# A change to a kernel

A Trainium2 kernel in raw Bass. Each change is traced through the code before it is run; then its result is given, and at the end why.

## The inputs

From the reference program:

~~~python
kernel_name = 'mk_perceiver_d2_seqx_r8_9b854c'
~~~

The reference program's inputs, by name, type and shape:

~~~text
x: float32 [128, 32, 128]
ctx_1024: float32 [128, 257, 128]
mask_1x1xSxS2_fk0: float32 [1, 1, 32, 257]
mask_BxS2_bk0: bool [128, 257]
L0_attn_w_qkv: float32 [128, 3072]
L0_attn_w_out: float32 [1024, 128]
L0_attn_b_out: float32 [128]
L0_ffn_ln1_weight: float32 [128]
L0_ffn_ln1_bias: float32 [128]
L0_ffn_ln2_weight: float32 [128]
L0_ffn_ln2_bias: float32 [128]
L0_ffn_qkv_weight: float32 [192, 128]
L0_ffn_proj_weight: float32 [128, 128]
L0_ffn_router_weight: float32 [128, 8]
L0_ffn_moe_w1: float32 [8, 128, 256]
L0_ffn_moe_w2: float32 [8, 256, 128]
L1_xattn_Wq: float32 [128, 128]
L1_xattn_Wk: float32 [128, 128]
L1_xattn_Wv: float32 [128, 128]
L1_xattn_Wo: float32 [128, 128]
L1_attn_norm_w: float32 [128]
L1_attn_Wq: float32 [128, 1024]
L1_attn_Wkv: float32 [128, 1024]
L1_attn_Wout: float32 [512, 128]
L1_attn_q_gamma: float32 [16, 64]
L1_attn_k_gamma: float32 [8, 64]
L1_ffn_w1s: float32 [128, 512]
L1_ffn_w2s: float32 [128, 512]
L1_ffn_w3s: float32 [512, 128]
L1_ffn_W1: float32 [8, 128, 512]
L1_ffn_W2: float32 [8, 128, 512]
L1_ffn_W3: float32 [8, 512, 128]
L1_ffn_Wg: float32 [128, 8]
~~~

## The kernel

This version passes the check below. Parts that the changes do not touch are left out, as marked.

~~~python
from contextlib import ExitStack
import numpy as np
import concourse.bass as bass
from concourse import mybir
ALU = mybir.AluOpType
ACT = mybir.ActivationFunctionType
F32 = mybir.dt.float32
U8 = mybir.dt.uint8
U32 = mybir.dt.uint32
AX = mybir.AxisListType.X
P = 128
B, S, D = 128, 32, 128
NT = B * S // P
# ... lines 14 to 19 left out
ST = NT + 8
NR = 20
# ... lines 22 to 33 left out
def wait(eng, sem, value):
    if isinstance(value, int) and value <= 0:
        return
    eng.wait_ge(sem, value)
# ... lines 38 to 41 left out
def ts(t, w):
    return bass.ds(t * w, w)
# ... lines 44 to 60 left out
def residual_tile(dve, k, t, add, chain, done, late=1):
# ... lines 62 to 96 left out
def stage_ctx_glu(nc, k, x, ident, ctxN, ctx_last, ahead):
    NC, LAST = 2, J - 1
    JF = NC * P
    with ExitStack() as ctx:
        def sb(name, shape, dt=F32):
            return ctx.enter_context(nc.sbuf_tensor("glu_" + name, shape, dt))
# ... lines 103 to 111 left out
        xT = [sb(f"xT{i}", [P, P]) for i in range(2)]
# ... lines 113 to 115 left out
        pX, pG, pY, pH = k.bank[0], k.bank[5], k.bank[6], k.bank[7]
        pC = k.bank[1:5]
        FIRST = WAYS
        GROUPS = ((0, FIRST), (4, 12), (12, 22), (22, 32))
# ... lines 120 to 140 left out
        added = sem("residual_chain")
# ... lines 142 to 145 left out
        def _(sp):
# ... lines 147 to 152 left out
            def load_x(g):
                lo, hi = GROUPS[g]
# ... lines 155 to 185 left out
            def transpose(t, slot):
                pe.wait_ge(normed, t + 1)
                wait(pe, xt_ready, t)
                pe.transpose(pX[:, 0:P], xn[slot % 2][:, :], k.ident[:, :]).then_inc(turned, 1)
# ... lines 190 to 282 left out
        def _(dve):
            def look(t, slot):
                dve.bn_stats(x_stats[slot][:, :], k.X[:, t, :]).then_inc(stats, 1)
# ... lines 286 to 374 left out
def spread(ap, n):
    return ap.unsqueeze(2).broadcast_to([ap.shape[0], ap.shape[1], n])
def stage_linear_attention(nc, k, w, wo, bo, ahead):
# ... lines 378 to 382 left out
    with ExitStack() as ctx:
        def sb(name, shape, dt=F32):
            return ctx.enter_context(nc.sbuf_tensor("lin_" + name, shape, dt))
# ... lines 386 to 390 left out
        xT = [sb(f"xT{i}", [P, P]) for i in range(2)]
# ... lines 392 to 428 left out
        added = sem("residual_chain")
# ... lines 430 to 440 left out
        def _(pe):
# ... lines 442 to 510 left out
            def body(t, slot, first, last):
# ... lines 512 to 514 left out
                for h in range(2):
                    before = (t, 0) if h else (t - 1, 1)
# ... lines 517 to 546 left out
        def _(act):
# ... lines 548 to 574 left out
            def body(t, slot, first, last):
                if first:
                    x_copy(t, slot)
                for h in range(2):
                    u = unit(t, h)
                    before = (t, 0) if h else (t - 1, 1)
# ... lines 581 to 683 left out
def stage_clamped_attention(nc, k, w_q, w_kv, wo, gam, nw, mask, empty, slots, ahead):
# ... lines 685 to 690 left out
    with ExitStack() as ctx:
        def sb(name, shape, dt=F32):
            return ctx.enter_context(nc.sbuf_tensor("gqa_" + name, shape, dt))
# ... lines 694 to 701 left out
        xT = [sb(f"xT{i}", [P, P]) for i in range(2)]
# ... lines 703 to 732 left out
        added = sem("residual_chain")
# ... lines 734 to 1023 left out
def stage_norm_transpose(nc, k, name, src, rows, wb=None, wr=None, hidden=False):
    with ExitStack() as ctx:
        def sb(nm, shape, dt=F32):
            return ctx.enter_context(nc.sbuf_tensor(f"{name}_{nm}", shape, dt))
        def sem(nm):
            return k.semaphore(f"{name}_{nm}")
        pT, pL = k.bank[0:3], k.bank[3]
# ... lines 1031 to 1058 left out
        def _(dve):
            for t in range(NT):
                dve.tensor_scalar(rows[:, t, 0:D], src[:, t, :], k.MV[:, t, 0:1], rstd[:, t:t + 1],
                                  ALU.subtract, ALU.mult).then_inc(normed, 1)
# ... lines 1063 to 1065 left out
def stage_batch_attention(nc, k, w_q, w_k, w_v, hdiag, cadd):
    G, QH, HD = 4, 4, 8
    W, AT0 = 32, 24
    VB = 2 * AT0 + HD
    SCALE = HD ** -0.5
    with ExitStack() as ctx:
        def sb(name, shape, dt=F32):
            return ctx.enter_context(nc.sbuf_tensor("bat_" + name, shape, dt))
# ... lines 1074 to 1082 left out
        ones = sb("ones_between_zeros", [P, VB])
# ... lines 1084 to 1087 left out
        pS, pT, pO, pF = k.bank[0:4], k.bank[4:6], k.bank[6], k.bank[7]
# ... lines 1089 to 1092 left out
        ones_set, scaled = sem("ones_set"), sem("head_diag_scaled")
        staged, f_made, kept = sem("ln_staged"), sem("qkv_made"), sem("rows_kept")
# ... lines 1095 to 1105 left out
        def _(pe):
# ... lines 1107 to 1137 left out
            def body(s, slot, first, last):
                if first:
                    warm_up(pe, k, pO, 4)
                    pe.wait_ge(ones_set, 4)
# ... lines 1142 to 1160 left out
        def _(act):
# ... lines 1162 to 1174 left out
            def t_copy(s, slot, g):
                act.wait_ge(t_made, G * s + g + 1)
                wait(act, pv_made, s - 1)
                act.activation(pt[slot][g][:, :], pT[g % 2][:, :], ACT.Copy).then_inc(t_copied, 1)
            def keep_row(t):
                act.activation(k.HID[:, t, :], k.X[:, t, :], ACT.Identity, bias=k.SHIFT[:, ts(t, 1)],
                               scale=k.RSTD[:, ts(t, 1)]).then_inc(kept, 1)
            def body(s, slot, first, last):
                if first:
                    act.wait_ge(ones_set, 4)
# ... lines 1185 to 1206 left out
        def _(pool):
# ... lines 1208 to 1210 left out
            def spread_k(s, slot):
                pool.wait_ge(qk_copied, s + 1)
                wait(pool, s_made, G * (s - 1))
                pool.tensor_tensor(kb[slot][:, :, :], qk[slot][:, 1, :].unsqueeze(1).broadcast_to([P, QH, P]),
                                   spread(hscaled[:, :], P), ALU.mult).then_inc(k_spread, 1)
            def shift(s, g):
                pool.wait_ge(s_max, QH * (G * s + g + 1))
                pool.tensor_tensor(sx[g][:, :, :], sx[g][:, :, :], spread(mx[g][:, :], P),
                                   ALU.subtract).then_inc(s_shifted, 1)
            def body(s, slot, first, last):
                if first:
                    stage(s, slot)
                    for i in range(2):
                        pool.memset(va[i][:, :, :], 0.0).then_inc(ones_set, 1)
                    pool.memset(ones[:, :], 0.0).then_inc(ones_set, 1)
                    pool.wait_ge(ones_set, 3)
                    pool.memset(ones[:, AT0:AT0 + HD], 1.0).then_inc(ones_set, 1)
# ... lines 1228 to 1240 left out
        def _(dve):
# ... lines 1242 to 1249 left out
            def o_norm(s, slot):
                dve.wait_ge(pv_made, s + 1)
                dve.reciprocal(rs[slot][:, :], pO[:, RC]).then_inc(recip, 1)
# ... lines 1253 to 1262 left out
def stage_projection(nc, k, w, wb, wr, kept):
# ... lines 1264 to 1266 left out
    with ExitStack() as ctx:
        def sb(name, shape, dt=F32):
            return ctx.enter_context(nc.sbuf_tensor("prj_" + name, shape, dt))
# ... lines 1270 to 1272 left out
        pY, pT, pL = k.bank[0:4], k.bank[4:6], k.bank[6]
# ... lines 1274 to 1313 left out
        def _(act):
# ... lines 1315 to 1317 left out
            def copy(g):
                act.wait_ge(turned, g + 1)
                act.activation(k.LT[:, span(g), :], pT[g % 2][:, :].rearrange("p (t n) -> p t n", n=P), ACT.Identity,
                               bias=wb[:, 1:2], scale=wb[:, 0:1]).then_inc(copied, 1)
# ... lines 1322 to 1327 left out
        def _(dve):
# ... lines 1329 to 1338 left out
            def norm(g):
                dve.wait_ge(rooted, g + 1)
                dve.reciprocal(k.RSTD[:, span(g)], k.SD[:, span(g)]).then_inc(rstd_ready, 1)
                dve.wait_ge(rstd_ready, g + 1)
                wait(dve, turned, g - 1)
                for i, t in enumerate(tiles(g)):
                    dve.tensor_scalar(row(g, i), k.HID[:, t, :], k.MV[:, t, 0:1], k.RSTD[:, t:t + 1],
                                      ALU.subtract, ALU.mult).then_inc(normed, 1)
# ... lines 1347 to 1354 left out
        def _(pool):
            for g in range(NG):
                pool.wait_ge(hid_added, g + 1)
                pool.tensor_tensor(k.X[:, span(g), :], k.X[:, span(g), :], k.HID[:, span(g), :], ALU.add)\
                    .then_inc(summed, 1)
                if g < KEPT:
                    pool.wait_ge(normed, W * g + W)
# ... lines 1362 to 1377 stand in the diff
    SHARE, PLACE = D, D + 1
    with ExitStack() as ctx:
        def sb(name, shape, dt=F32):
            return ctx.enter_context(nc.sbuf_tensor("moe_" + name, shape, dt))
        sems, scope = [], ExitStack()
        def sem(name):
# ... lines 1384 to 1390 stand in the diff
        acc = [sb(f"prefix{i}", [P, NT, E]) for i in range(2)]
        need, full = sb("tokens_of", [P, E]), sb("tiles_compared", [P, E, NR])
        ends = [sb(f"ends{i}", [P, E]) for i in range(2)]
        spot, picks = sb("spot", [P, NR, E]), sb("picked_spot", [P, NR, E])
        spots = [sb(f"slot_float{c}", [P, NR]) for c in range(2)]
        slots = [sb(f"slot{c}", [P, NR], U32) for c in range(2)]
# ... lines 1397 to 1407 stand in the diff
        h_made, gelued, y_made, added, stats = (sem(n) for n in ("h_made", "gelu_done", "y_made", "added", "stats"))
        numbered, slots_known, tiles_known = sem("rows_numbered"), sem("slots_known"), sem("tiles_known")
        scattered = k.semaphore("moe_rows_scattered")
        pool_waited, paired, joined = (sem(n) for n in ("pool_waited", "results_paired", "results_added"))
        fetched = [sem(f"results_landed{g}") for g in range(len(GROUPS))]
        landed = [sem(f"rows_landed{i}") for i in range(WAYS)]
        stored = [k.semaphore(f"moe_y_stored{i}") for i in range(OUTS)]
        turned, xt_ready, picked, th_made, t_gelued, ty_made, y_scaled = (sem(n) for n in (
# ... lines 1416 to 1433 left out
        def _(sp):
            clear_stale(sp, k)
            sp.wait_ge(scattered, 16 * 2 * NR)
            def again(before, t, slot, stores):
                sp.wait_ge(turned, before + 1)
                sp.wait_ge(stored[slot % OUTS], 16 * stores)
                sp.dma_start(xr[slot][:, :], rows[ts(t, P), :]).then_inc(landed[slot], 16)
            for slot in range(WAYS):
                sp.dma_start(xr[slot][:, :], rows[ts(slot, P), :]).then_inc(landed[slot], 16)
# ... lines 1443 to 1447 left out
            for g, (lo, hi) in enumerate(GROUPS):
                for c, dst in enumerate((k.HID, k.AT)):
                    of = results[c * NR * P:(c + 1) * NR * P, :].rearrange("(p t) d -> p t d", t=NR)
                    sp.dma_start(dst[:, lo:hi, :], of[:, lo:hi, :]).then_inc(fetched[g], 16)
# ... lines 1452 to 1457 stand in the diff
            for c in range(2):
                pool.wait_ge(slots_known, c + 1)
                for t in range(NR):
                    pool.indirect_dma_start(rows, bass.IndirectOffsetOnAxis(slots[c][:, t:t + 1], 0), kept[c][:, t, :],
                                            None).then_inc(scattered, 16)
            def body(t, slot):
                pool.wait_ge(y_scaled, t + 1)
                pool.sem_inc(pool_waited, 1)
                pool.indirect_dma_start(results, bass.IndirectOffsetOnAxis(xr[slot][:, PLACE:PLACE + 1].bitcast(U32), 0),
                                        yo[slot % OUTS][:, :], None).then_inc(stored[slot % OUTS], 16)
            tiles(pool, body)
            for g, (lo, hi) in enumerate(GROUPS):
                pool.wait_ge(fetched[g], 32)
# ... lines 1471 to 1495 stand in the diff
                    for e in range(E):
                        n = E * i + e
# ... lines 1498 to 1505 stand in the diff
                wait(pe, xt_ready, t - 1)
                pe.transpose(pX[slot % 2][:, 0:P], xr[slot][:, 0:D], k.ident[:, :]).then_inc(turned, 1)
            def slot_h(t, slot):
                pe.wait_ge(xt_ready, t + 1)
# ... lines 1510 to 1525 stand in the diff
                    transpose(t, slot)
                if not ends_at(t):
                    transpose(t + 1, (slot + 1) % WAYS)
                slot_h(t, slot)
# ... lines 1530 to 1533 left out
            dense(range(EARLY), True)
            pe.wait_ge(gelued, NF * E * EARLY)
            pe.wait_ge(added, TB * E * EARLY)
# ... lines 1537 to 1539 left out
            dense(range(EARLY, len(DENSE)), False)
        @block.scalar
        def _(act):
            def dense(some):
                for i in some:
                    for e in range(E):
                        n = E * i + e
                        wait(act, y_made, n - 1)
                        for c in range(NF):
                            act.wait_ge(h_made, NF * n + c + 1)
                            act.activation(ge[e % 2][:, c, :], pH[e % 2][c][:, :], ACT.Gelu_apprx_tanh).then_inc(gelued, 1)
            def x_copy(t, slot):
                act.wait_ge(turned, t + 1)
                wait(act, th_made, t - 1)
                act.activation(xT[slot % 2][:, :], pX[slot % 2][:, 0:P], ACT.Identity, bias=wb[:, 1:2],
                               scale=wb[:, 0:1]).then_inc(xt_ready, 1)
            def body(t, slot):
# ... lines 1557 to 1560 left out
                act.wait_ge(th_made, t + 1)
                wait(act, ty_made, t - 1)
                act.activation(tg[slot % 2][:, :], pT[slot % 2][:, 0:F], ACT.Gelu_apprx_tanh).then_inc(t_gelued, 1)
            act.wait_ge(shifted, 1)
            act.activation(pr[:, :, :], pr[:, :, :], ACT.Exp).then_inc(exped, 1)
            dense(range(EARLY))
            tiles(act, body)
            dense(range(EARLY, len(DENSE)))
        @block.vector
        def _(dve):
            count = [0]
            def link(ins):
# ... lines 1573 to 1609 stand in the diff
            link(dve.tensor_copy(need[:, :], ends[0][:, :]))
            d, n = 1, 0
            while d < E:
                link(dve.tensor_copy(ends[1 - n][:, 0:d], ends[n][:, 0:d]))
                link(dve.tensor_tensor(ends[1 - n][:, d:], ends[n][:, d:], ends[n][:, 0:E - d], ALU.add))
                d, n = 2 * d, 1 - n
            link(dve.tensor_tensor(need[:, :], ends[n][:, :], need[:, :], ALU.subtract))
# ... lines 1617 to 1631 stand in the diff
            dve.tensor_scalar(tile_expert[:, :], te[:, :], float(E - 1), None, ALU.min).then_inc(tiles_known, 1)
            looked = [0]
            def look(lo, hi):
                for t in range(lo, hi):
                    dve.bn_stats(k.BNS[:, t, :], k.X[:, t, :]).then_inc(stats, 1)
                looked[0] += hi - lo
                aggregate(dve, k, stats, looked[0], lo, hi)
            def take(i, e):
                n = E * i + e
                dve.wait_ge(y_made, n + 1)
                for m in range(TB):
                    t = DENSE[i] * TB + m
                    if e:
                        dve.wait_ge(added, TB * n - TB + m + 1)
                    dve.scalar_tensor_tensor(out=k.X[:, t, :], in0=pY[e % BANKS][:, m * D:(m + 1) * D],
                                             scalar=k.COMB[:, t, e:e + 1], in1=k.X[:, t, :],
# ... lines 1648 to 1655 stand in the diff
                dve.tensor_scalar(yo[slot % OUTS][:, :], pZ[slot % 2][:, 0:D], xr[slot][:, SHARE:SHARE + 1], None,
                                  ALU.mult).then_inc(y_scaled, 1)
            def body(t, slot):
                if begins(t):
                    pick(t, slot)
# ... lines 1661 to 1666 left out
            def join(g, lo, hi):
                dve.wait_ge(paired, g + 1)
                dve.tensor_tensor(k.X[:, lo:hi, :], k.X[:, lo:hi, :], k.HID[:, lo:hi, :], ALU.add).then_inc(joined, 1)
                dve.wait_ge(joined, g + 1)
                look(lo, hi)
            for i in range(EARLY):
                for e in range(E):
# ... lines 1674 to 1689 stand in the diff
    TB = 4
    NB, FIRST = NT // TB, 6
    WAYS = 6
    GROUPS = ((0, 8), (8, 16), (16, 24), (24, 28), (28, 32))
    v1, v2, v3 = shared
    with ExitStack() as ctx:
        def sb(name, shape, dt=F32):
            return ctx.enter_context(nc.sbuf_tensor(name, shape, dt))
# ... lines 1698 to 1701 left out
        ones = sb("top_ones", [P, P])
        sel, tmp = sb("top_selected", [P, NT, E]), sb("top_tmp", [P, NT, E])
        acc = [sb(f"top_prefix{i}", [P, NT, E]) for i in range(2)]
        top = sb("top_top", [P, NT])
        need, full = sb("top_tokens_of", [P, E]), sb("top_tiles_compared", [P, E, NT])
# ... lines 1707 to 1712 left out
        xT = [sb(f"slt_xT{i}", [P, P]) for i in range(2)]
        ta = [sb(f"slt_gelu{i}", [P, F]) for i in range(2)]
        tg = [sb(f"slt_gh_T{i}", [P, F]) for i in range(2)]
        we = [sb(f"slt_w{i}", [P, 2, F]) for i in range(2)]
        yo = [sb(f"slt_y{i}", [P, D]) for i in range(2)]
        pA, pB, pSY, pT = k.bank[0:2], k.bank[2:4], k.bank[4:6], k.bank[4:6]
        pR, pC, pY = k.bank[6], k.bank[7], k.bank[6:8]
        chain, ones_set, sel_ready, ranked, slots_known = (sem(n) for n in (
            "chain", "ones_set", "selected_ready", "ranks_made", "slots_known"))
        a_made, b_made, gelued, gated, sy_made, added = (sem(n) for n in (
            "a_made", "b_made", "gelu_done", "gated", "shared_y_made", "shared_added"))
        scattered, summed, kept = sem("rows_scattered"), sem("results_added"), sem("out_stored")
        numbered, pool_waited = sem("rows_numbered"), sem("pool_waited")
        gathered = [sem(f"results_landed{g}") for g in range(len(GROUPS))]
        landed = [sem(f"rows_landed{i}") for i in range(WAYS)]
        stored = [sem(f"y_stored{i}") for i in range(2)]
        turned, xt_ready, picked, h_made, t_gelued, t_gated, y_made, y_copied = (sem(n) for n in (
# ... lines 1730 to 1733 left out
        def _(sp):
            def load(t, slot):
                sp.dma_start(xr[slot][:, :], rows[ts(t, P), :]).then_inc(landed[slot], 16)
# ... lines 1737 to 1740 left out
            def again(before, t, w, stores):
                sp.wait_ge(turned, before + 1)
# ... lines 1743 to 1753 left out
            for g, (lo, hi) in enumerate(GROUPS):
                sp.dma_start(res[:, lo:hi, :], of_tokens[:, lo:hi, :]).then_inc(gathered[g], 16)
            rows_of = out.rearrange("(t b) s h -> (b s) t h", b=BT)
            for g, (lo, hi) in enumerate(GROUPS):
                sp.wait_ge(summed, g + 1)
                sp.dma_start(rows_of[:, lo:hi, :], k.X[:, lo:hi, :]).then_inc(kept, 16)
            sp.wait_ge(kept, 16 * len(GROUPS))
        @block.gpsimd
        def _(pool):
            pool.memset(ones[:, :], 1.0).then_inc(ones_set, 1)
            pool.tensor_copy(k.XN[:, :, D:D + 1].bitcast(U32), tokens[:, :].unsqueeze(2)).then_inc(numbered, 1)
            pool.wait_ge(numbered, 1)
            pool.wait_ge(slots_known, 1)
# ... lines 1767 to 1776 left out
        def _(pe):
# ... lines 1778 to 1783 left out
            def shared_y(b, c):
                pe.wait_ge(gated, b * NF + c + 1)
                if c == 0:
                    wait(pe, added, TB * (b - 1))
# ... lines 1788 to 1792 left out
            def ranks():
                pe.wait_ge(ones_set, 1)
                pe.wait_ge(sel_ready, 1)
                pe.matmul(pR[:, 0:NT * E], low[:, :], sel[:, :, :], start=True, stop=True)
                pe.matmul(pC[:, 0:NT * E], ones[:, :], sel[:, :, :], start=True, stop=True).then_inc(ranked, 1)
            def transpose(t, slot):
                pe.wait_ge(landed[slot], 16 * (t // WAYS + 1) if isinstance(t, int) else
                           16 * ((t - slot) // WAYS + 1))
                wait(pe, xt_ready, t - 1)
                pe.transpose(pT[slot % 2][:, 0:P], xr[slot][:, 0:D], k.ident[:, :]).then_inc(turned, 1)
            def h(t, slot):
                pe.wait_ge(xt_ready, t + 1)
                pe.wait_ge(picked, t + 1)
# ... lines 1806 to 1839 left out
            pe.wait_ge(added, TB * FIRST)
            pe.wait_ge(slots_known, 1)
# ... lines 1842 to 1851 left out
        def _(act):
# ... lines 1853 to 1856 left out
            def x_copy(t, slot):
                act.wait_ge(turned, t + 1)
                wait(act, h_made, 2 * (t - 1))
                act.activation(xT[slot % 2][:, :], pT[slot % 2][:, 0:P], ACT.Copy).then_inc(xt_ready, 1)
# ... lines 1861 to 1883 left out
        def _(dve):
            count = [0]
            def link(ins):
                ins.then_inc(chain, 1)
                count[0] += 1
                dve.wait_ge(chain, count[0])
# ... lines 1890 to 1895 left out
            def add(b):
                dve.wait_ge(sy_made, NF * b + NF)
                dve.tensor_tensor(k.X[:, ts(b, TB), :], k.X[:, ts(b, TB), :],
                                  pSY[b % 2][:, :].rearrange("p (i d) -> p i d", d=D), ALU.add).then_inc(added, TB)
            def sum_results(g, lo, hi):
                dve.wait_ge(gathered[g], 16)
                dve.wait_ge(added, hi)
                dve.tensor_tensor(k.X[:, lo:hi, :], k.X[:, lo:hi, :], res[:, lo:hi, :], ALU.add).then_inc(summed, 1)
            def pick(t, slot):
                e = dve.value_load(k.TE[0:1, ts(t, 1)], min_val=0, max_val=E - 1)
                wait(dve, h_made, 2 * (t - 1))
                dve.tensor_copy(we[slot % 2][:, :, :], w12[:, ts(e, 2), :]).then_inc(picked, 1)
            def body(t, slot, first, last):
                if first:
                    dve.wait_ge(slots_known, 1)
# ... lines 1911 to 1920 left out
            dve.sem_inc(sel_ready, 1)
            gate(0, 0)
            dve.wait_ge(ranked, 1)
            in_tile = pC[:, 0:NT * E].rearrange("p (t e) -> p t e", e=E)
# ... lines 1925 to 1955 left out
            dve.tensor_copy(k.SLOT[:, :], top[:, :]).then_inc(slots_known, 1)
# ... lines 1957 to 1973 left out
def stage_cross_attention(nc, k, d, preloaded, ahead):
# ... lines 1975 to 1977 left out
    with ExitStack() as ctx:
        def sb(name, shape, dt=F32):
            return ctx.enter_context(nc.sbuf_tensor("xat_" + name, shape, dt))
# ... lines 1981 to 1989 left out
        xT = [sb(f"xT{i}", [P, P]) for i in range(2)]
# ... lines 1991 to 2018 left out
        kept, ck_ready, mkept, padded, mb_ready, negated = (sem(n) for n in (
# ... lines 2020 to 2026 left out
        y_made, added = sem("y_made"), sem("residual_chain")
# ... lines 2028 to 2052 left out
        def _(pe):
# ... lines 2054 to 2112 left out
            def body(t, slot, first, last):
# ... lines 2114 to 2166 left out
                if last:
# ... lines 2168 to 2172 left out
                    pe.wait_ge(added, 2 * (t - 1) + 1)
# ... lines 2174 to 2185 left out
        def _(act):
            def x_copy(t, slot, at):
                act.wait_ge(turned, t + 1)
                wait(act, q_made, t - 1)
                act.activation(xT[slot][:, :], unit_bank(*at)[:, 0:P], ACT.Copy).then_inc(xt_ready, 1)
# ... lines 2191 to 2206 left out
            def p_copy(t, slot, j):
# ... lines 2208 to 2210 left out
                act.activation(pl[j % 2][:, :, :], spread(sx[j % 2][:, :, LAST], 32), ACT.Copy).then_inc(p_spread, 1)
# ... lines 2212 to 2241 left out
        def _(pool):
            def spread_r(t, slot, j):
# ... lines 2244 to 2246 left out
                pool.tensor_tensor(rw[j % 2][:, :, :], spread(rs[j % 2][:, :], 32),
                                   hrow[:, :].unsqueeze(1).broadcast_to([P, G, 32]), ALU.mult).then_inc(r_spread, 1)
            def read_pad(t, slot):
                pool.wait_ge(pad_landed[slot], 16 * (half(t, slot) + 1))
                pool.sem_inc(pool_waited, 1)
                pool.tensor_scalar(keep[:, :, :], pad[slot][:, :, :], -1.0, 1.0, ALU.mult, ALU.add).then_inc(kept, 1)
                pool.tensor_scalar(mp[:, :, :], pad[slot][:, :, :], PADDED, 0.0, ALU.mult, ALU.add).then_inc(padded, 1)
            def keep_mask(t, slot):
                pool.wait_ge(kept, t + 1)
# ... lines 2256 to 2277 left out
            def body(t, slot, first, last):
                if first:
                    pool.wait_ge(pad_landed[slot], 16)
                    pool.tensor_scalar(keep[:, :, :], pad[slot][:, :, :], -1.0, 1.0, ALU.mult, ALU.add).then_inc(kept, 1)
                    pool.wait_ge(kept, 1)
# ... lines 2283 to 2305 left out
        def _(dve):
            def norm(t, slot):
                wait(dve, turned, t - 1)
                dve.tensor_scalar(xn[slot][:, :], k.X[:, t, :], k.MV[:, t, 0:1], k.RSTD[:, ts(t, 1)],
                                  ALU.subtract, ALU.mult).then_inc(normed, 1)
# ... lines 2311 to 2337 left out
            def reciprocal(t, slot, j):
                u = BT * t + j
                dve.wait_ge(s_exp, G * u + G)
                wait(dve, r_spread, u - 1)
                dve.reciprocal(rs[j % 2][:, :], sm[j % 2][:, :]).then_inc(recip, 1)
# ... lines 2343 to 2365 left out
            def body(t, slot, first, last):
                if first:
# ... lines 2368 to 2372 left out
                    dve.wait_ge(kept, 1)
# ... lines 2374 to 2426 left out
def build(nc, a, out):
    with ExitStack() as ctx:
        k = Core(nc, ctx)
        def sb(name, shape, dt=F32):
            return ctx.enter_context(nc.sbuf_tensor(name, shape, dt))
        k.psum = ctx.enter_context(nc.psum_tensor("bank", [P, 8, 512], F32))
        k.bank = [k.psum[:, i, :] for i in range(8)]
# ... lines 2434 to 2443 left out
        k.COMB = sb("expert_shares", [P, NT, 8])
        gqa = [sb("gqa_w_q", [P, 2, 512]), sb("gqa_w_kv", [P, 2, 512]), sb("gqa_w_out", [P, 4, D]),
               sb("gqa_gamma", [P, 2, 6]), sb("gqa_norm_w", [P, 1]), sb("gqa_causal", [P, S])]
        low, down = sb("earlier_rows", [P, P]), sb("countdown", [P, 8])
        with ExitStack() as early:
            def eb(name, shape):
                return early.enter_context(nc.sbuf_tensor(name, shape, F32))
            lin = [eb("lin_w_qkv", [P, 3, 2, 512]), eb("lin_w_out", [P, 8, D]), eb("lin_b_out", [P, D])]
            bat = [eb("bat_w_q", [P, P]), eb("bat_w_k", [P, P]), eb("bat_w_v", [P, 32]), eb("bat_head_diag", [P, 4]),
# ... lines 2453 to 2459 stand in the diff
                ("q_table", [P, 2, 2 * P]), ("cos_k", [P, J]), ("sin_k", [P, J]), ("head_in_group", [P, 4]),
                ("mask", [P, J]), ("head_of_row", [P, 32]))]
            for_linear = [(lin[0][:, :, :, :], a["lin_wqkv"]), (lin[1][:, :, :], a["lin_wout"]),
                          (lin[2][:, :], a["lin_bout"][0].partition_broadcast(P))]
            for_batch = [(t[:, :], a[n]) for t, n in zip(
# ... lines 2465 to 2471 stand in the diff
            for_clamped = [(t[tuple(slice(None) for _ in t.shape)], a[n]) for t, n in zip(
                gqa, ("gqa_wq", "gqa_wkv", "gqa_wout", "gqa_gamma", "gqa_normw", "causal"))]
            stage_ctx_glu(nc, k, a["x"], a["ident"], a["ctxN"], a["ctx_last"], for_linear)
            deviation_phase(nc, k, "ln2")
            stage_linear_attention(nc, k, *lin, for_batch + for_experts + for_cross)
            with ExitStack() as moe:
                k.HID = moe.enter_context(nc.sbuf_tensor("hidden", [P, NT, D], F32))
                k.LT = moe.enter_context(nc.sbuf_tensor("ln_T", [P, NT, P], F32))
                k.AT = moe.enter_context(nc.sbuf_tensor("attn_T", [P, NT, P], F32))
                deviation_phase(nc, k, "ln3", twice=True)
                stage_norm_transpose(nc, k, "ln3b", k.X, k.AT, ln_b, hidden=True)
# ... lines 2483 to 2489 stand in the diff
        k.TE = sb("expert_of_tile", [P, ST], U32)
        counts, router = sb("counts", [P, ST]), sb("glx_router", [P, 8])
        tokens = sb("token_numbers", [P, NT], U32)
        w12, w3 = sb("expert_w12", [P, 16, 512]), sb("expert_w3", [P, 8 * 512])
        shared = [sb("shared_w1", [P, 512]), sb("shared_w2", [P, 512]), sb("shared_w3", [P, 4, D])]
        for_last = [(counts[:, :], a["counts"]), (tokens[:, :], a["token_numbers"]), (router[:, :], a["glx_router"]),
# ... lines 2496 to 2500 left out
        k.LT, k.XN = sb("ln6_T", [P, NT, P]), sb("rows_normed", [P, NT, D + 1])
        deviation_phase(nc, k, "ln6")
        stage_norm_transpose(nc, k, "ln6a", k.X, k.XN, wr=router)
        stage_routed_experts(nc, k, low, down, counts, shared, w12, w3, tokens, a["slot_rows"], a["token_results"], out)
# ... lines 2505 to 2509 left out
def layouts(i):
# ... lines 2511 to 2523 left out
    o["lin_bout"] = g["L0_attn_b_out"].reshape(1, D)
    o["causal"] = (row[:, None] % S <= np.arange(S)[None]).astype(np.float32)
    order = [half * 8 + 2 * (2 * (c // 2) + r) + c % 2 for half in range(2) for c in range(4) for r in range(2)]
    o["gqa_wq"] = g["L1_attn_Wq"].reshape(D, 16, 64)[:, order].reshape(D, 2, 512)
    o["gqa_wkv"] = g["L1_attn_Wkv"].reshape(D, 2, 2, 256).transpose(0, 2, 1, 3).reshape(D, 2, 512)
    o["gqa_wout"] = g["L1_attn_Wout"].reshape(4, P, D).transpose(1, 0, 2)
    qg = g["L1_attn_q_gamma"][order].reshape(2, 4, P)
    kg = g["L1_attn_k_gamma"].reshape(2, 2, P)
    o["gqa_gamma"] = np.concatenate([qg, kg], 1).transpose(2, 0, 1)
    o["gqa_normw"] = g["L1_attn_norm_w"].reshape(D, 1)
    qkv = g["L0_ffn_qkv_weight"].reshape(4, 48, D)
    o["bat_wq"] = qkv[:, 0:32].reshape(P, D).T
    o["bat_wk"] = np.tile(qkv[:, 32:40], (1, 4, 1)).reshape(P, D).T
    o["bat_wv"] = qkv[:, 40:48].reshape(32, D).T
    o["bat_wproj"] = g["L0_ffn_proj_weight"].T
    o["bat_head_diag"] = ((row[:, None] % 32) // 8 == np.arange(4)[None]).astype(np.float32)
    o["bat_causal"] = np.where(row[:, None] >= row[None], 0.0, -1e30).astype(np.float32)
    o["moe_ln1"] = np.stack([g["L0_ffn_ln1_weight"], g["L0_ffn_ln1_bias"]], 1)
    o["moe_ln2"] = np.stack([g["L0_ffn_ln2_weight"], g["L0_ffn_ln2_bias"]], 1)
# ... lines 2543 to 2550 stand in the diff
    unused = np.zeros((NS * P, D + 2), np.float32)
    unused.view(np.uint32)[:, D + 1] = 2 * NR * P + np.arange(NS * P)
    o["moe_empty"] = unused
    o["counts"] = np.tile(np.arange(ST, dtype=np.float32), (P, 1))
    o["token_numbers"] = (row[:, None] * NT + np.arange(NT)[None]).astype(np.uint32)
    empty = np.zeros((ST * P, D + 1), np.float32)
    empty.view(np.uint32)[:, D] = NT * P + np.arange(ST * P)
    o["empty_rows"] = empty
    o["glx_router"] = g["L1_ffn_Wg"]
    o["glx_w12"] = np.stack([g["L1_ffn_W1"], g["L1_ffn_W2"]], 1).transpose(2, 0, 1, 3).reshape(P, 16, 512)
    o["glx_w3"] = g["L1_ffn_W3"].reshape(8, 4, P, D).transpose(2, 0, 1, 3).reshape(P, -1)
    o["glx_shared1"], o["glx_shared2"] = g["L1_ffn_w1s"][None], g["L1_ffn_w2s"][None]
    o["glx_shared3"] = g["L1_ffn_w3s"].reshape(1, 4, P, D).transpose(0, 2, 1, 3)
    swap = np.arange(P) ^ 1
# ... lines 2565 to 2567 left out
    inv = (1.0 / 10000.0 ** (np.arange(0, 8, 2, dtype=np.float32) / 8)).astype(np.float32)
    angle = np.arange(J, dtype=np.float32)[:, None] * np.concatenate([inv, inv])[None]
# ... lines 2570 to 2590 left out
    for name, shape in (("moe_rows", (NS * P, D + 2)), ("moe_results", (2 * NR * P + NS * P, D)), ("slot_rows", (ST * P, D + 1)), ("token_results", (NT * P + ST * P, D))):
# ... lines 2592 to 2595 left out
~~~

## The check

Each version is built for the chip and then run in the instruction-level simulator with its race detector on. The run must end, and the outputs must be finite and agree with the reference within bounds. A version can fail by a data race, a semaphore race, a deadlock, NaN or inf, wrong values, a read of memory that it has not written, or a refusal by the build. The simulator fills memory that was never written with NaN and refuses most reads of bytes that still belong to an earlier tile. The race detector takes semaphore waits and drains, with what follows from them, as order. Queue order serves between TensorE's matmuls and transposes, except in the row-tile case below; on another engine it does not order a compute instruction's write after an earlier compute instruction's read, whatever the distance. It also counts as data races, when nothing orders them, two engines on one PSUM bank and 32-partition quadrant, reads included; two matmuls from different row tiles of one tiling mode into one bank and quadrant; and two Pool instructions in which different Q7 cores both read or both write the same 16 partitions, the cores being counted from each operand's start partition. A wait on an engine's compute instruction covers its earlier compute instructions. Most reads of SBUF or PSUM bytes last written under another tensor's name are refused, padding included.

## Change 1, to the kernel above

~~~diff
--- before.py
+++ after.py
@@ -1362,16 +1362,17 @@
                     pool.tensor_copy(kept[1][:, span(g), 0:D], kept[0][:, span(g), 0:D]).then_inc(doubled, 1)
 def first_of(dve, link, tmp, onehot, values, top, down):
     link(dve.tensor_tensor(tmp, values, spread(top, 8), ALU.is_equal))
-    link(dve.tensor_tensor(tmp, tmp, down.unsqueeze(1).broadcast_to([P, NT, 8]), ALU.mult))
+    link(dve.tensor_tensor(tmp, tmp, down.unsqueeze(1).broadcast_to([P, top.shape[1], 8]), ALU.mult))
     link(dve.tensor_reduce(top, tmp, AX, ALU.max))
     link(dve.tensor_tensor(onehot, tmp, spread(top, 8), ALU.is_equal))
-def stage_experts_two(nc, k, low, down, at, places, kept, wb, w1, w2, rows, results):
+def stage_experts_two(nc, k, low, down, at, places, kept, wb, wp, rows, results):
     E, F = 8, 256
     CAP = -(-(B * S * 2 * 5) // (E * 4))
     NF = F // P
     TB = 4
     DENSE = tuple(range(NR // TB, NT // TB))
     EARLY = 2
+    LATE = 4
     BANKS = 4
     WAYS, OUTS = 8, 4
     GROUPS = ((0, 8), (8, 16), (16, NR))
@@ -1384,7 +1385,7 @@
             sems.append(scope.enter_context(nc.semaphore("moe_" + name)))
             return sems[-1]
         ge = [sb(f"gelu{i}", [P, NF, TB * P]) for i in range(2)]
-        ones = sb("ones", [P, P])
+        ones, minus = sb("ones", [P, P]), sb("minus_ones", [P, P])
         top, top2, tot = sb("top", [P, NT]), sb("top2", [P, NT]), sb("total", [P, NT])
         pr, tmp, sel = (sb(n, [P, NT, E]) for n in ("probs", "tmp", "selected"))
         oh = [sb(f"onehot{c}", [P, NT, E]) for c in range(2)]
@@ -1397,11 +1398,13 @@
         past, te, tile_expert = sb("tiles_past", [P, NS, E]), sb("tile_count", [P, NS]), sb("tile_expert", [P, NS], U32)
         xr = [sb(f"slot_row{i}", [P, D + 2]) for i in range(WAYS)]
         xT = [sb(f"slot_xT{i}", [P, P]) for i in range(2)]
-        we = [sb(f"picked_w1{i}", [P, F]) for i in range(2)]
+        we = [sb(f"picked_w{i}", [P, 2 * F]) for i in range(4)]
         tg = [sb(f"slot_gelu{i}", [P, F]) for i in range(2)]
         yo = [sb(f"slot_y{i}", [P, D]) for i in range(OUTS)]
         pH, pY = (k.bank[0:2], k.bank[2:4]), k.bank[4:8]
-        pR, pC = k.bank[7][:, 0:NT * E], k.bank[7][:, NT * E:2 * NT * E]
+        PARTS = ((0, NR), (NR, NT))
+        pR = [k.bank[6 + part][:, 0:(hi - lo) * E] for part, (lo, hi) in enumerate(PARTS)]
+        pC = [k.bank[6 + part][:, (hi - lo) * E:2 * (hi - lo) * E] for part, (lo, hi) in enumerate(PARTS)]
         pX, pT, pZ = k.bank[0:2], k.bank[2:4], k.bank[6:8]
         ones_set, chain, exped, sel_ready, ranked, shifted, known = (sem(n) for n in (
             "ones_set", "chain", "exp_done", "selected_ready", "ranks_made", "shifted", "shares_known"))
@@ -1452,6 +1455,7 @@
         @block.gpsimd
         def _(pool):
             pool.memset(ones[:, :], 1.0).then_inc(ones_set, 1)
+            pool.memset(minus[:, :], -1.0).then_inc(ones_set, 1)
             for c in range(2):
                 pool.tensor_copy(kept[c][:, :, PLACE:PLACE + 1].bitcast(U32), places[:, c, :].unsqueeze(2)).then_inc(numbered, 1)
             pool.wait_ge(numbered, 2)
@@ -1471,25 +1475,27 @@
                 pool.tensor_tensor(k.HID[:, lo:hi, :], k.HID[:, lo:hi, :], k.AT[:, lo:hi, :], ALU.add).then_inc(paired, 1)
         @block.tensor
         def _(pe):
-            def ranks():
-                pe.wait_ge(ones_set, 1)
-                pe.wait_ge(sel_ready, 1)
-                pe.matmul(pR, low[:, :], sel[:, :, :], start=True, stop=True)
-                pe.matmul(pC, ones[:, :], sel[:, :, :], start=True, stop=True).then_inc(ranked, 1)
+            def ranks(part):
+                lo, hi = PARTS[part]
+                pe.wait_ge(ones_set, 2)
+                pe.wait_ge(sel_ready, part + 1)
+                pe.matmul(pR[part], low[:, :], sel[:, lo:hi, :], start=True, stop=False)
+                pe.matmul(pR[part], minus[:, :], sel[:, lo:hi, :], start=False, stop=True)
+                pe.matmul(pC[part], ones[:, :], sel[:, lo:hi, :], start=True, stop=True).then_inc(ranked, 1)
             def h(n, b, e):
                 wait(pe, gelued, NF * (n - 1))
                 for c in range(NF):
-                    pe.matmul(pH[e % 2][c][:, :], w1[:, e * F + c * P:e * F + (c + 1) * P], k.LT[:, ts(b, TB), :],
+                    pe.matmul(pH[e % 2][c][:, :], wp[:, 2 * e * F + c * P:2 * e * F + (c + 1) * P], k.LT[:, ts(b, TB), :],
                               start=True, stop=True).then_inc(h_made, 1)
             def y(n, e):
                 pe.wait_ge(gelued, NF * n + NF)
                 wait(pe, added, TB * (n - BANKS + 1))
-                if n == BANKS - 1:
-                    pe.wait_ge(known, 1)
+                if BANKS - 2 <= n < BANKS:
+                    pe.wait_ge(known, n - BANKS + 3)
                 for i in range(TB):
                     for c in range(NF):
                         m = pe.matmul(pY[e % BANKS][:, i * D:(i + 1) * D], ge[e % 2][:, c, i * P:(i + 1) * P],
-                                      w2[:, (e * NF + c) * D:(e * NF + c + 1) * D], start=(c == 0), stop=(c == NF - 1))
+                                      wp[:, (2 * e + 1) * F + c * D:(2 * e + 1) * F + (c + 1) * D], start=(c == 0), stop=(c == NF - 1))
                 m.then_inc(y_made, 1)
             def dense(some, ranking):
                 for i in some:
@@ -1498,8 +1504,8 @@
                         h(n, DENSE[i], e)
                         if e or i != some[0]:
                             y(n - 1, (e - 1) % E)
-                        if ranking and i == 0 and e == 2:
-                            ranks()
+                        if ranking and i == 0 and 1 <= e < 3:
+                            ranks(e - 1)
                 y(E * some[-1] + E - 1, E - 1)
             def transpose(t, slot):
                 pe.wait_ge(landed[slot], 16 * (turns(t, slot, WAYS) + 1))
@@ -1510,16 +1516,15 @@
                 pe.wait_ge(picked, t + 1)
                 wait(pe, t_gelued, t - 1)
                 for c in range(NF):
-                    m = pe.matmul(pT[slot % 2][:, c * P:(c + 1) * P], we[slot % 2][:, c * P:(c + 1) * P], xT[slot % 2][:, :],
+                    m = pe.matmul(pT[slot % 2][:, c * P:(c + 1) * P], we[slot % 4][:, c * P:(c + 1) * P], xT[slot % 2][:, :],
                                   start=True, stop=True)
                 m.then_inc(th_made, 1)
             def slot_y(t, slot):
-                e = pe.value_load(tile_expert[0:1, ts(t, 1)], min_val=0, max_val=E - 1)
                 pe.wait_ge(t_gelued, t + 1)
                 wait(pe, y_scaled, t - 1)
                 for c in range(NF):
                     m = pe.matmul(pZ[slot % 2][:, 0:D], tg[slot % 2][:, c * P:(c + 1) * P],
-                                  w2[:, bass.ds(e * F + c * D, D)], start=(c == 0), stop=(c == NF - 1))
+                                  we[slot % 4][:, F + c * D:F + (c + 1) * D], start=(c == 0), stop=(c == NF - 1))
                 m.then_inc(ty_made, 1)
             def body(t, slot):
                 if begins(t):
@@ -1573,37 +1578,57 @@
                 ins.then_inc(chain, 1)
                 count[0] += 1
                 dve.wait_ge(chain, count[0])
+            def choose(lo, hi):
+                p, o0, o1, c = pr[:, lo:hi, :], oh[0][:, lo:hi, :], oh[1][:, lo:hi, :], k.COMB[:, lo:hi, :]
+                a, b, sums, t = top[:, lo:hi], top2[:, lo:hi], tot[:, lo:hi], tmp[:, lo:hi, :]
+                link(dve.tensor_reduce(sums, p, AX, ALU.add))
+                link(dve.reciprocal(sums, sums))
+                link(dve.tensor_tensor(p, p, spread(sums, E), ALU.mult))
+                link(dve.tensor_reduce(a, p, AX, ALU.max))
+                link(dve.tensor_copy(sums, a))
+                first_of(dve, link, t, o0, p, a, down[:, :])
+                link(dve.scalar_tensor_tensor(out=c, in0=o0, scalar=-2.0, in1=p, op0=ALU.mult, op1=ALU.add))
+                link(dve.tensor_reduce(b, c, AX, ALU.max))
+                link(dve.tensor_tensor(sums, sums, b, ALU.add))
+                first_of(dve, link, t, o1, c, b, down[:, :])
+                dve.tensor_tensor(sel[:, lo:hi, :], o0, o1, ALU.add).then_inc(sel_ready, 1)
+            def share(part, lo, hi):
+                dve.wait_ge(sel_ready, part + 1)
+                link(dve.reciprocal(tot[:, lo:hi], tot[:, lo:hi]))
+                link(dve.tensor_tensor(pr[:, lo:hi, :], pr[:, lo:hi, :], spread(tot[:, lo:hi], E), ALU.mult))
+                link(dve.tensor_tensor(pr[:, lo:hi, :], pr[:, lo:hi, :], sel[:, lo:hi, :], ALU.mult))
+            def rank(part, lo, hi, before):
+                n = hi - lo
+                dve.wait_ge(ranked, part + 1)
+                link(dve.tensor_copy(acc[0][:, lo:hi, :], pC[part].rearrange("p (t e) -> p t e", e=E)))
+                if before is not None:
+                    link(dve.tensor_tensor(acc[0][:, lo, :], acc[0][:, lo, :], before, ALU.add))
+                d, a = 1, 0
+                while d < n:
+                    link(dve.tensor_copy(acc[1 - a][:, lo:lo + d, :], acc[a][:, lo:lo + d, :]))
+                    link(dve.tensor_tensor(acc[1 - a][:, lo + d:hi, :], acc[a][:, lo + d:hi, :], acc[a][:, lo:hi - d, :],
+                                           ALU.add))
+                    d, a = 2 * d, 1 - a
+                link(dve.tensor_tensor(tmp[:, lo:hi, :], acc[a][:, lo:hi, :], pR[part].rearrange("p (t e) -> p t e", e=E),
+                                       ALU.add))
+                dve.scalar_tensor_tensor(out=k.COMB[:, lo:hi, 0:E], in0=tmp[:, lo:hi, :], scalar=float(CAP),
+                                         in1=pr[:, lo:hi, :], op0=ALU.is_lt, op1=ALU.mult).then_inc(known, 1)
+                dve.wait_ge(known, part + 1)
+                return acc[a][:, hi - 1, :]
+            def slot_numbers(c):
+                link(dve.tensor_tensor(picks[:, :, :], spot[:, :, :], oh[c][:, 0:NR, :], ALU.mult))
+                link(dve.tensor_reduce(spots[c][:, :], picks[:, :, :], AX, ALU.add))
+                link(dve.tensor_tensor(picks[:, :, :], k.COMB[:, 0:NR, :], oh[c][:, 0:NR, :], ALU.mult))
+                link(dve.tensor_reduce(kept[c][:, :, SHARE], picks[:, :, :], AX, ALU.add))
+                dve.tensor_copy(slots[c][:, :], spots[c][:, :]).then_inc(slots_known, 1)
             link(dve.tensor_reduce(top[:, :], k.LG[:, :, :], AX, ALU.max))
             dve.tensor_tensor(pr[:, :, :], k.LG[:, :, :], spread(top[:, :], E), ALU.subtract).then_inc(shifted, 1)
             dve.wait_ge(exped, 1)
-            link(dve.tensor_reduce(tot[:, :], pr[:, :, :], AX, ALU.add))
-            link(dve.reciprocal(tot[:, :], tot[:, :]))
-            link(dve.tensor_tensor(pr[:, :, :], pr[:, :, :], spread(tot[:, :], E), ALU.mult))
-            link(dve.tensor_reduce(top[:, :], pr[:, :, :], AX, ALU.max))
-            link(dve.tensor_copy(tot[:, :], top[:, :]))
-            first_of(dve, link, tmp[:, :, :], oh[0][:, :, :], pr[:, :, :], top[:, :], down[:, :])
-            link(dve.scalar_tensor_tensor(out=k.COMB[:, :, :], in0=oh[0][:, :, :], scalar=-2.0, in1=pr[:, :, :],
-                                          op0=ALU.mult, op1=ALU.add))
-            link(dve.tensor_reduce(top2[:, :], k.COMB[:, :, :], AX, ALU.max))
-            link(dve.tensor_tensor(tot[:, :], tot[:, :], top2[:, :], ALU.add))
-            first_of(dve, link, tmp[:, :, :], oh[1][:, :, :], k.COMB[:, :, :], top2[:, :], down[:, :])
-            dve.tensor_tensor(sel[:, :, :], oh[0][:, :, :], oh[1][:, :, :], ALU.add).then_inc(sel_ready, 1)
-            dve.wait_ge(sel_ready, 1)
-            link(dve.reciprocal(tot[:, :], tot[:, :]))
-            link(dve.tensor_tensor(pr[:, :, :], pr[:, :, :], spread(tot[:, :], E), ALU.mult))
-            link(dve.tensor_tensor(pr[:, :, :], pr[:, :, :], sel[:, :, :], ALU.mult))
-            dve.wait_ge(ranked, 1)
-            in_tile = pC.rearrange("p (t e) -> p t e", e=E)
-            link(dve.tensor_copy(acc[0][:, :, :], in_tile))
-            d, a = 1, 0
-            while d < NT:
-                link(dve.tensor_copy(acc[1 - a][:, 0:d, :], acc[a][:, 0:d, :]))
-                link(dve.tensor_tensor(acc[1 - a][:, d:, :], acc[a][:, d:, :], acc[a][:, 0:NT - d, :], ALU.add))
-                d, a = 2 * d, 1 - a
-            link(dve.tensor_tensor(tmp[:, :, :], acc[a][:, :, :], in_tile, ALU.subtract))
-            link(dve.tensor_tensor(tmp[:, :, :], tmp[:, :, :], pR.rearrange("p (t e) -> p t e", e=E),
-                                   ALU.add))
-            link(dve.tensor_scalar(need[:, :], acc[a][:, NR - 1, :], 1.0 / P, None, ALU.mult))
+            choose(*PARTS[0])
+            share(0, *PARTS[0])
+            choose(*PARTS[1])
+            counts = rank(0, *PARTS[0], None)
+            link(dve.tensor_scalar(need[:, :], counts, 1.0 / P, None, ALU.mult))
             link(dve.tensor_tensor(full[:, :, :], spread(need[:, :], NR),
                                    at[:, 0:NR].unsqueeze(1).broadcast_to([P, E, NR]), ALU.is_gt))
             link(dve.tensor_reduce(ends[0][:, :], full[:, :, :], AX, ALU.add))
@@ -1617,15 +1642,10 @@
             link(dve.tensor_scalar(need[:, :], need[:, :], float(P), None, ALU.mult))
             link(dve.tensor_tensor(spot[:, :, :], tmp[:, 0:NR, :], need[:, :].unsqueeze(1).broadcast_to([P, NR, E]),
                                    ALU.add))
-            link(dve.tensor_scalar(tmp[:, :, :], tmp[:, :, :], float(CAP), None, ALU.is_lt))
-            dve.tensor_tensor(k.COMB[:, :, 0:E], pr[:, :, :], tmp[:, :, :], ALU.mult).then_inc(known, 1)
-            dve.wait_ge(known, 1)
-            for c in range(2):
-                link(dve.tensor_tensor(picks[:, :, :], spot[:, :, :], oh[c][:, 0:NR, :], ALU.mult))
-                link(dve.tensor_reduce(spots[c][:, :], picks[:, :, :], AX, ALU.add))
-                link(dve.tensor_tensor(picks[:, :, :], k.COMB[:, 0:NR, :], oh[c][:, 0:NR, :], ALU.mult))
-                link(dve.tensor_reduce(kept[c][:, :, SHARE], picks[:, :, :], AX, ALU.add))
-                dve.tensor_copy(slots[c][:, :], spots[c][:, :]).then_inc(slots_known, 1)
+            slot_numbers(0)
+            share(1, *PARTS[1])
+            rank(1, *PARTS[1], counts)
+            slot_numbers(1)
             link(dve.tensor_tensor(past[:, :, :], ends[n][:, :].unsqueeze(1).broadcast_to([P, NS, E]),
                                    spread(at[:, 0:NS], E), ALU.is_le))
             link(dve.tensor_reduce(te[:, :], past[:, :, :], AX, ALU.add))
@@ -1648,8 +1668,8 @@
                                              op0=ALU.mult, op1=ALU.add).then_inc(added, 1)
             def pick(t, slot):
                 e = dve.value_load(tile_expert[0:1, ts(t, 1)], min_val=0, max_val=E - 1)
-                wait(dve, th_made, t - 1)
-                dve.tensor_copy(we[slot % 2][:, :], w1[:, ts(e, F)]).then_inc(picked, 1)
+                wait(dve, ty_made, t - 3)
+                dve.tensor_copy(we[slot % 4][:, :], wp[:, bass.ds(e * 2 * F, 2 * F)]).then_inc(picked, 1)
             def y_scale(t, slot):
                 dve.wait_ge(ty_made, t + 1)
                 wait(dve, stored[slot % OUTS], 16 * turns(t, slot, OUTS))
@@ -1674,16 +1694,15 @@
                     take(i, e)
             dve.wait_ge(tiles_known, 1)
             tiles(dve, body)
-            lo, mid, hi = NR, TB * DENSE[EARLY], NT
             dve.wait_ge(added, TB * E * EARLY)
-            look(lo, mid)
+            look(NR, TB * DENSE[EARLY])
             for i in range(EARLY, len(DENSE)):
                 for e in range(E):
                     take(i, e)
-                    if i == len(DENSE) - 1 and 4 <= e < 4 + len(GROUPS):
-                        join(e - 4, *GROUPS[e - 4])
-            dve.wait_ge(added, TB * E * len(DENSE))
-            look(mid, hi)
+                    if i == len(DENSE) - 1 and LATE <= e < LATE + len(GROUPS):
+                        join(e - LATE, *GROUPS[e - LATE])
+                dve.wait_ge(added, TB * E * (i + 1))
+                look(TB * DENSE[i], TB * DENSE[i] + TB)
 def stage_routed_experts(nc, k, low, down, at, shared, w12, w3, tokens, rows, results, out):
     E, F = 8, 512
     NF = F // P
@@ -2453,7 +2472,7 @@
                    eb("bat_causal_add", [P, P])]
             wproj = eb("prj_w", [P, D])
             ln_b, ln_d, router = eb("ln3b_weight_bias", [P, 2]), eb("ln3d_weight_bias", [P, 2]), eb("moe_router", [P, 8])
-            moe_w = [eb("moe_w1", [P, 8 * 256]), eb("moe_w2", [P, 8 * 2 * D])]
+            moe_w = eb("moe_w", [P, 8 * 512])
             at, places = eb("moe_counts", [P, NS]), early.enter_context(nc.sbuf_tensor("moe_places", [P, 2, NR], U32))
             xat = [eb("xat_" + n, shape) for n, shape in (
                 ("w_q", [P, P]), ("w_q_swapped", [P, P]), ("w_k", [P, P]), ("w_v", [P, P]), ("w_out", [P, P]),
@@ -2465,7 +2484,7 @@
                 bat + [wproj, ln_b, ln_d, router, low, down],
                 ("bat_wq", "bat_wk", "bat_wv", "bat_head_diag", "bat_causal", "bat_wproj", "moe_ln1", "moe_ln2",
                  "moe_router", "earlier", "countdown"))]
-            for_experts = [(moe_w[0][:, :], a["moe_w1"]), (moe_w[1][:, :], a["moe_w2"]), (at[:, :], a["moe_counts"]),
+            for_experts = [(moe_w[:, :], a["moe_w"]), (at[:, :], a["moe_counts"]),
                            (places[:, :, :], a["moe_places"]), (a["moe_rows"], a["moe_empty"])]
             for_cross = [(t[tuple(slice(None) for _ in t.shape)], a["xat_" + n]) for t, n in zip(
                 xat, ("wq", "wq_rot", "wk", "wv", "wo", "q_table", "cos_k", "sin_k", "head_in_group", "mask", "head_of_row"))]
@@ -2483,7 +2502,7 @@
                 stage_batch_attention(nc, k, *bat)
                 kept = [moe.enter_context(nc.sbuf_tensor(f"moe_rows_kept{c}", [P, NR, D + 2], F32)) for c in range(2)]
                 stage_projection(nc, k, wproj, ln_d, router, kept)
-                stage_experts_two(nc, k, low, down, at, places, kept, ln_d, *moe_w, a["moe_rows"], a["moe_results"])
+                stage_experts_two(nc, k, low, down, at, places, kept, ln_d, moe_w, a["moe_rows"], a["moe_results"])
             deviation_phase(nc, k, "ln4")
             stage_cross_attention(nc, k, a, xat, for_clamped)
         k.SLOT = sb("slot_of_token", [P, NT], U32)
@@ -2543,8 +2562,9 @@
     o["moe_router"] = g["L0_ffn_router_weight"]
     o["earlier"] = (row[:, None] < row[None]).astype(np.float32)
     o["countdown"] = np.tile(np.arange(8, 0, -1, dtype=np.float32), (P, 1))
-    o["moe_w1"] = g["L0_ffn_moe_w1"].transpose(1, 0, 2).reshape(P, -1)
-    o["moe_w2"] = g["L0_ffn_moe_w2"].reshape(8, 2, P, D).transpose(2, 0, 1, 3).reshape(P, -1)
+    o["moe_w"] = np.concatenate([g["L0_ffn_moe_w1"].transpose(1, 0, 2),
+                                 g["L0_ffn_moe_w2"].reshape(8, 2, P, D).transpose(2, 0, 1, 3).reshape(P, 8, -1)],
+                                axis=2).reshape(P, -1)
     o["moe_counts"] = np.tile(np.arange(NS, dtype=np.float32), (P, 1))
     o["moe_places"] = (np.arange(2)[None, :, None] * NR * P + row[:, None, None] * NR
                        + np.arange(NR)[None, None]).astype(np.uint32)
~~~

### Trace

1. Hunks in order.
   - `first_of` broadcasts `down` to `top.shape[1]` instead of NT.
   - The stage takes one weight tensor `wp`, and `LATE = 4` is added.
   - `minus` [P,P] is added. `we` becomes four tensors [P,512]. `pR`/`pC` are split over banks 6 and 7 by `PARTS = ((0,20),(20,32))`.
   - Pool memsets `minus` and raises `ones_set`.
   - PE: `ranks(part)` runs at e = 1 and 2, the `known` waits change, weights are indexed in `wp`, and slot weights come from `we[slot % 4]`.
   - DVE: `choose`, `share` and `rank` run by part, `slot_numbers` by `c`.
   - `pick` waits on `ty_made` and copies 512 columns. The tail `look` is restructured.
   - `build` and `layouts` merge `moe_w1` and `moe_w2`.

2. PE order against banks 6 and 7. For i=0 the queue is h(0); h(1), y(0), ranks(0); h(2), y(1), ranks(1); h(3), y(2); and so on. y(0) and y(1) write banks 4 and 5. y(2) writes bank 6 under `known >= 2-4+3 = 1`, and y(3) writes bank 7 under `known >= 2`. Does DVE still read bank 6 when y(2) starts? `rank(0)` reads `pC[0]` and `pR[0]` in linked instructions, then raises `known` to 1, so those reads are finished. `rank(1)` does the same for bank 7 before `known` is 2. While DVE reads bank 6, PE can only write bank 7 or lower banks. y(4) onward follow y(3) on PE and wait on `added`.

3. Deadlock. `rank(0)` needs `ranked >= 1`, which follows y(0); y(0) needs `gelued >= 2` and no `added`. ranks(0) needs `sel_ready >= 1` from `choose(0)`. `rank(1)` needs `ranked >= 2`: this needs h(2) (`gelued >= 2`), y(1) (`gelued >= 4`) and `sel_ready >= 2` from `choose(1)`, which DVE issues before `rank(0)`. ACT for n=1 waits on `y_made` 0, for n=2 on 1, already given by y(0). y(1) and ranks(1) wait on no `known`. y(2) needs only `known` 1, and y(3) needs `known` 2, with ranks(1) already behind PE. No cycle.

4. Accumulation in one bank. `pR` starts with start=True, then `minus` adds with start=False to the same columns. Only after that does `pC` start in the same bank with start=True. By the Trainium skill's PSUM page, a first matmul clears the bank's written-bits, not its data; the `pR` group is complete by then, so its sums stay. Columns are 0:160 and 160:320 in bank 6, and 0:96 and 96:192 in bank 7, all within 512.

5. Arithmetic. The old position was inclusive prefix − in_tile + earlier rows. The new `pR` is earlier rows − in_tile, since `minus` contributes −count, and it is added to the prefix. The terms are small integers, exact in fp32. For part 0, n=20: d = 1, 2, 4, 8, 16 gives five trips and a=1. At d=16, `lo:lo+16` is copied and 16:20 adds 0:4, which fills all 20. For part 1, n=12: d = 1, 2, 4, 8 gives a=0; at d=8, tiles 28:32 add 20:24. `before` is `acc[1][:, 19, :]`, added to tile 20 ahead of the scan, so every later prefix contains it exactly once. Does part 1 overwrite `counts`? It writes tiles 20:32 only. `need` uses tile 19 = NR-1, as before.

6. Shares. In the old code `COMB = pr * (tmp < CAP)`; the new scalar_tensor_tensor computes `(tmp is_lt CAP) * pr`. `share` applies reciprocal, scaling and `sel` before each `rank`. `rank(0)` no longer replaces `tmp` with a mask, so `spot` reads true positions from `tmp[:, 0:NR]`. `choose(1)` runs between `share(0)` and `rank(0)` but touches only tiles 20:32 of `pr`, `oh`, `top`, `top2`, `tot`, `tmp`, `sel` and COMB.

7. DVE orders. The unlinked instructions in the helpers are `sel`, COMB in `rank`, and `slots`. `share(part)` waits on `sel_ready >= part+1` before reading `sel`. `rank` waits on `known >= part+1` itself, so `slot_numbers(0)` reads finished COMB. Could PE read a `sel` range being written? ranks(0) reads tiles 0:20 while `choose(1)` writes 20:32, disjoint. `slots[c]` is written once each, and Pool waits on `slots_known >= c+1`. `slot_numbers(1)` writes `kept[1]` and `slots[1]` while DMAs read `kept[0]` and `slots[0]`. `picks` is reused only after linked reads. Name shadowing: `n` and `a` in the helpers are local, and outer `n` still selects `ends[n]`.

8. Operand shapes. `first_of` gets top [P,20] or [P,12], and `down` broadcasts to [P,20,8] or [P,12,8]. `acc[0][:, lo, :]` and `before` are both [P,8]. DVE sees at most one PSUM tensor input: SBUF `acc` with PSUM `pR`. Matmul outputs of 160 and 96 columns match `sel` slices of 20·8 and 12·8. The `first_of` caller in the routed stage is left out; `spread(top, 8)` already needs `top` to have shape [P,n].

9. Pool. Two memsets raise `ones_set` to 2, and PE waits for 2 before using either. `minus` is written under its own name before its read.

10. Weights. Each expert holds 512 columns, w1 then w2. `h` reads `2eF + cP`: e=7, c=1 is 3712:3840. `y` reads `(2e+1)F + cD`: e=7, c=1 is 15·256+128 = 3968:4096, the end. The layout concatenates (P,8,256) with (P,8,2·D) on axis 2, the same order. `pick` copies from `e*512`, at most 3584:4096. Slot w1 is at `c*P` and w2 at `F + c*D`, consistent.

11. Slot weight rotation. WAYS = 8, so `slot % 4` equals t modulo 4. pick(t) overwrites the weights of tile t-4, whose last reader is slot_y(t-4), counted at `ty_made = t-3`; the wait is exactly that. For t=4 it waits for 1, for t=9 for 6. slot_h(t) waits on `picked >= t+1`, and slot_y(t) follows it on PE, so dropping the PE value_load removes no needed order. Could the wait hang? It asks for a tile at least three behind the one being picked, while `y_scale` waits on `ty_made >= t+1`; pick and scale order is in lines left out, but a one-tile lookahead satisfies it. A register t gives t-3 instead of t-1; the split in `tiles` is left out, and nothing printed shows a bad first value.

12. Tail. `look(20, 28)` as before; i=2 takes tiles 28:32, joins at e = 4, 5, 6, then waits on `added >= 96` and calls look(28, 32). Same counts as the removed lines.

13. Space. `we` grows from 2 KiB to 8 KiB and `minus` adds 512 bytes; `moe_w` is 16 KiB as before. The large printed tensors sum to roughly 160 KiB against about 208 KiB, though Core's own are left out. The length of `ahead` drops by one; its counting is left out.

14. Weighing. No fault was found. The riskiest access is y(2) writing bank 6 while DVE ranks part 0, closed by `pe.wait_ge(known, n - BANKS + 3)`; next is the `we` rotation, closed by `wait(dve, ty_made, t - 3)`. The remaining doubt lies in the unseen `tiles` split and the space total. The expectation is a pass.

Verdict before the run: it passes the check (chance of passing: 87 in 100).

### Result

The version passed the check. It also gave the right result on a Trainium2 chip.

## Why change 1 passed

A near version failed with a data race:

~~~text
PsumBankConflict: PSUM bank conflict (core 0): PE WRITE(bank) and the earlier DVE READ(bank) both use PSUM bank 7, partitions 0-31, and nothing orders them: the earlier instruction is DVE instruction #2244 and engine PE is only synchronized with DVE instructions through #2243.
Prior Instruction I-6998 : DVE TensorCopy wait:S[moe_ranks_made]>=1 out=[dt.float32@moe_prefix0_set:[[256, 128], [1, 160]]] in=[dt.float32@bank_set+3744:[[4096, 128], [1, 160]]]  update:S[moe_chain]++1
[cut]
~~~

From that version to this one:

~~~diff
--- before.py
+++ after.py
@@ -1404,6 +1404,6 @@
         pH, pY = (k.bank[0:2], k.bank[2:4]), k.bank[4:8]
         PARTS = ((0, NR), (NR, NT))
-        pR = [k.bank[7][:, 2 * lo * E:(lo + hi) * E] for lo, hi in PARTS]
-        pC = [k.bank[7][:, (lo + hi) * E:2 * hi * E] for lo, hi in PARTS]
+        pR = [k.bank[6 + part][:, 0:(hi - lo) * E] for part, (lo, hi) in enumerate(PARTS)]
+        pC = [k.bank[6 + part][:, (hi - lo) * E:2 * (hi - lo) * E] for part, (lo, hi) in enumerate(PARTS)]
         pX, pT, pZ = k.bank[0:2], k.bank[2:4], k.bank[6:8]
         ones_set, chain, exped, sel_ready, ranked, shifted, known = (sem(n) for n in (
@@ -1491,6 +1491,6 @@
                 pe.wait_ge(gelued, NF * n + NF)
                 wait(pe, added, TB * (n - BANKS + 1))
-                if n == BANKS - 1:
-                    pe.wait_ge(known, 2)
+                if BANKS - 2 <= n < BANKS:
+                    pe.wait_ge(known, n - BANKS + 3)
                 for i in range(TB):
                     for c in range(NF):
~~~

The delicate place is ranking in two parts. DVE queues `choose(*PARTS[1])` ahead of `rank(0, ...)`, so `sel_ready` can reach 2 before `rank(0)` reads PSUM. PE's `ranks(1)` waits only for `ones_set`, `sel_ready` and its own queue, none of which covers the reads of `pR[0]` and `pC[0]`.

The near version kept both parts in `k.bank[7]`. The DVE read named in the message is a 160-column TensorCopy into `moe_prefix0` from offset 3744 = 7·512 + 160, which is that version's `pC[0]`. The message does not name the PE write, but the printed code leaves only `ranks(1)`: `ranks(0)` comes before `ranked` 1, and y(3), the first dense write to bank 7, waits for `known` 2. Columns were disjoint, but the rule in the message and on the Trainium skill's PSUM page counts bank and 32-partition quadrant, not address.

`pR = [k.bank[6 + part][:, 0:(hi - lo) * E] ...]` and its `pC` twin put part 1 in bank 7 while DVE reads part 0 in bank 6. That makes dense y(2), which writes bank 6, a new hazard, so `if BANKS - 2 <= n < BANKS: pe.wait_ge(known, n - BANKS + 3)` holds y(2) for `known` 1 and y(3) for `known` 2. Each count is raised after that part's PSUM reads, which are linked. The pass occurred in the simulator and, separately, on a chip.

The trace in hindsight. The forecast was right. Step 2 decided it: y(2) waits for `known` 1, y(3) for 2, and during the bank 6 reads PE can reach only bank 7 or lower banks. It did not say that `ranks(1)` is free to run during `rank(0)`, the overlap that the near version hit; step 14 ranked y(2) first. Steps 11 and 13 leaned on left-out lines: the `tiles` split, the `ahead` counting and the roughly 160 KiB sum. The pass settles that the build accepts the space and that the `we` rotation neither hangs nor races in this run.

To carry over. When one PSUM result is split so that a second matmul group can run during the evacuation of the first, check that the groups use different banks or different 32-partition quadrants, and that every later matmul into the bank and quadrant of each part waits for that part's reads.
